# A change to a kernel

A Trainium2 kernel in raw Bass. Each change is traced through the code before it is run; then its result is given, and at the end why.

## The inputs

From the reference program:

~~~python
kernel_name = 'mk_gnn_resnorm_d4_gnn_r16_31a1ea'
~~~

The reference program's inputs, by name, type and shape:

~~~text
x: float32 [3125, 64]
src: int32 [103125]
dst: int32 [103125]
edge_attr_16: float32 [103125, 16]
edge_type_16: int32 [103125]
edge_type_4: int32 [103125]
edge_weight1: float32 [103125, 1]
L0_gnn_We: float32 [16, 64]
L0_gnn_be: float32 [64]
L0_gnn_W1: float32 [64, 64]
L0_gnn_b1: float32 [64]
L0_gnn_W2: float32 [64, 64]
L0_gnn_b2: float32 [64]
L1_gnn_We1: float32 [64, 128]
L1_gnn_as_e1: float32 [8, 16]
L1_gnn_ad_e1: float32 [8, 16]
L1_gnn_b_e1: float32 [128]
L1_gnn_bn1_g: float32 [128]
L1_gnn_bn1_b: float32 [128]
L1_gnn_We2: float32 [128, 256]
L1_gnn_as_e2: float32 [8, 32]
L1_gnn_ad_e2: float32 [8, 32]
L1_gnn_b_e2: float32 [32]
L1_gnn_Wd1: float32 [32, 128]
L1_gnn_as_d1: float32 [8, 16]
L1_gnn_ad_d1: float32 [8, 16]
L1_gnn_b_d1: float32 [128]
L1_gnn_bn2_g: float32 [128]
L1_gnn_bn2_b: float32 [128]
L1_gnn_Wd2: float32 [128, 512]
L1_gnn_as_d2: float32 [8, 64]
L1_gnn_ad_d2: float32 [8, 64]
L1_gnn_b_d2: float32 [64]
L2_gnn_W: float32 [4, 64, 64]
L2_gnn_b: float32 [4, 64]
L2_gnn_w_ih: float32 [192, 64]
L2_gnn_w_hh: float32 [192, 64]
L2_gnn_b_ih: float32 [192]
L2_gnn_b_hh: float32 [192]
L3_gnn_weight: float32 [16, 64, 64]
~~~

## The kernel

This version passes the check below. Parts that the changes do not touch are left out, as marked.

~~~python
from contextlib import ExitStack
import concourse.bass as bass
from concourse import mybir
ALU = mybir.AluOpType
ACT = mybir.ActivationFunctionType
AX = mybir.AxisListType.X
F32 = mybir.dt.float32
I32 = mybir.dt.int32
BF16 = mybir.dt.bfloat16
N, E, D = 3125, 103125, 64
NB = 25
NP = NB * 128
ACW = NP + 128
NS = 31
# ... lines 15 to 17 left out
SP, SL = 116, 896
K = 13
NG = NT // K
BIG = 1.0e30
# ... lines 22 to 24 left out
SW = 128 * NS
# ... lines 26 to 28 left out
SPL = 4064
class Sig:
    def __init__(self, sem, step=1):
        self.sem, self.step, self.sent, self.taken = sem, step, 0, 0
    def one(self):
        self.sent += self.step
        return self.sem, self.step
    def now(self):
        return self.sem, self.sent
    def next(self):
        self.taken += self.step
        return self.sem, self.taken
def build(nc, I, out):
    with ExitStack() as ctx:
        ctx.enter_context(nc.allow_non_contiguous_dma(reason="bias columns"))
        v, a, t, g, s = nc.vector, nc.scalar, nc.tensor, nc.gpsimd, nc.sync
        def sb(name, shape, dt=F32):
            return ctx.enter_context(nc.sbuf_tensor(name, shape, dt))
        def sig(name):
            return Sig(ctx.enter_context(nc.semaphore(name)))
        def dsig(name):
            return Sig(ctx.enter_context(nc.semaphore(name)), 16)
        def dram(name, shape, dt=F32):
            return nc.dram_tensor(name, shape, dt).ap()
        ps = [ctx.enter_context(nc.psum_tensor(f"ps{i}", [128, 512], F32)) for i in range(8)]
        V, A, T = sig("dve_done"), sig("act_done"), sig("pe_done")
        t2v, t2a, a2v = sig("pe_for_dve"), sig("pe_for_act"), sig("act_for_dve")
        const = sig("pool_consts")
        ident = sb("ident", [128, 128])
        iota = sb("iota", [128, 128])
        ones = sb("ones", [1, 128])
# ... lines 60 to 83 left out
        onec = sb("onec", [128, 1])
# ... lines 85 to 88 left out
        relS = small[:, 208:240]
# ... lines 90 to 100 left out
        edge_d = dram("edge_d", (128 * NTP, 8))
        cnt_d = dram("cnt_d", (NS << 21, 1), BF16)
        cnt4 = cnt_d.rearrange("(b p j c) o -> b p (j c o)", b=NS, p=128, c=128)
        key_d = dram("key_d", (SP, SL))
        flag_d = dram("flag_d", (4096, 2))
# ... lines 106 to 111 left out
        ctil = arena[:, 13234:13234 + NT].bitcast(I32)
        et4S = arena[0:SP, 14040:14040 + SL].bitcast(I32)
        krow = [ACC[:, ACW * (1 + j):ACW * (1 + j) + 2 * K * 128] for j in range(2)]
        zero = arena[:, 14950:15750].bitcast(BF16)
        types_in, key_out = dsig("types_in"), dsig("key_out")
        krow_in = [dsig("krow0_in"), dsig("krow1_in")]
        filled, flag0, flagged, counted = dsig("cnt_filled"), dsig("flag_zeroed"), dsig("flagged"), dsig("counted")
        counted_ready = sig("counts_ready")
# ... lines 120 to 126 stand in the diff
            for e in (v, a, t, g, s):
                for x in (V, A, T):
                    if x.sent:
                        e.wait_ge(*x.now())
                for x in (t2v, t2a, a2v):
                    if x.sent:
                        e.wait_ge(*x.now())
        def rv(x):
            return x[:, ::-1]
        HALVES = ((0, 403), (403, NT))
        def vector_scan(dst, src, back, init):
            v.wait_ge(*V.now())
            if back:
                v.tensor_tensor_scan(out=rv(dst), data0=rv(ne[:, :]), data1=rv(src), initial=init,
                                     op0=ALU.mult, op1=ALU.add).then_inc(*V.one())
            else:
                v.tensor_tensor_scan(out=dst, data0=ns[:, :], data1=src, initial=init,
                                     op0=ALU.mult, op1=ALU.add).then_inc(*V.one())
        def vector_carry(ends, back):
# ... lines 146 to 148 left out
            v.tensor_copy(cmp_, ends).then_inc(*V.one())
            mark["ends", back] = V.now()
            v.wait_ge(*t2v.next())
# ... lines 152 to 154 left out
            if back:
                v.tensor_tensor_scan(out=rv(cr[:, 0:SP - 1]), data0=rv(frow[0:1, 1, 1:SP]), data1=rv(er[:, 1:SP]),
                                     initial=0.0, op0=ALU.mult, op1=ALU.add).then_inc(*V.one())
            else:
                v.tensor_tensor_scan(out=cr[:, 1:SP], data0=frow[0:1, 0, 0:SP - 1], data1=er[:, 0:SP - 1],
                                     initial=0.0, op0=ALU.mult, op1=ALU.add).then_inc(*V.one())
            mark["carried", back] = V.now()
            v.wait_ge(*t2v.next())
            v.tensor_copy(res, ps[6][0:SP, 0:1]).then_inc(*V.one())
            return res
        def vector_prep():
            v.memset(ones[:, :], 1.0).then_inc(*V.one())
            v.memset(onec[:, :], 1.0).then_inc(*V.one())
            v.memset(ACC[:, 0:8 * SL], 0.0).then_inc(*V.one())
            v.memset(ACC[:, 8 * SL:8 * SL + 8 * NTP], -BIG).then_inc(*V.one())
# ... lines 170 to 175 left out
            v.tensor_tensor(out=ns[:, :], in0=dstS[:, 1:SL + 1], in1=dstS[:, 0:SL], op=ALU.is_equal).then_inc(*V.one())
            v.tensor_tensor(out=ne[:, :], in0=dstS[:, 1:SL + 1], in1=dstS[:, 2:SL + 2], op=ALU.is_equal).then_inc(*V.one())
# ... lines 178 to 181 left out
            v.wait_ge(*t2v.next())
            for i, (lo, hi) in enumerate(HALVES):
                v.tensor_tensor(out=rel[:, lo:hi], in0=dstT[:, lo:hi], in1=ps[i][:, 0:hi - lo],
                                op=ALU.subtract).then_inc(*V.one())
            v.tensor_reduce(out=cfl[:, 0:1], in_=ns[:, :], axis=AX, op=ALU.min).then_inc(*V.one())
            v.tensor_reduce(out=cfl[:, 1:2], in_=ne[:, :], axis=AX, op=ALU.min).then_inc(*V.one())
            v.wait_ge(*V.now())
            for k in range(2):
                v.tensor_copy(cb[:, 8 * k:8 * k + 8], cfl[:, k:k + 1].to_broadcast([SP, 8])).then_inc(*V.one())
            mark["cb"] = V.now()
            v.wait_ge(*t2v.next())
            v.tensor_copy(frow[:, 0:2, :].rearrange("h a p -> h (a p)"), ps[2][0:8, 0:2 * SP]).then_inc(*V.one())
            v.wait_ge(srcs_in.sem, 16)
            v.tensor_tensor(out=sf, in0=srcS, in1=dstS[:, 1:SL + 1], op=ALU.is_equal).then_inc(*V.one())
# ... lines 196 to 200 left out
            v.tensor_tensor(out=sa_, in0=sa_, in1=sb_, op=ALU.subtract).then_inc(*V.one())
# ... lines 202 to 206 left out
            v.reciprocal(sb_, sb_).then_inc(*V.one())
# ... lines 208 to 212 left out
            for c0, m in ((0, 4), (4, 3)):
                v.wait_ge(*t2v.next())
# ... lines 215 to 221 left out
        def vector_keys():
# ... lines 223 to 225 left out
            v.tensor_tensor(out=k3, in0=d3, in1=d3[:, :, 0:1].to_broadcast([SP, 7, 128]),
                            op=ALU.subtract).then_inc(*V.one())
# ... lines 228 to 282 left out
        def vector_segments(j):
# ... lines 284 to 288 left out
            v.tensor_tensor(out=flags, in0=dseg[b][:, 0:n, 1:129], in1=dseg[b][:, 0:n, 0:128],
                            op=ALU.is_equal).then_inc(*V.one())
            v.wait_ge(*V.now())
            v.tensor_scalar(flags, flags, -1.0, BIG, ALU.add, ALU.mult).then_inc(*V.one())
# ... lines 293 to 306 left out
        def sync_multiplicity(gi):
# ... lines 308 to 312 left out
            if gi % 2 == 0:
# ... lines 314 to 316 left out
                s.dma_start(krow[p % 2], row.partition_broadcast(128)).then_inc(*krow_in[p % 2].one())
                s.dma_start(cnt4[gi // 2][:, 0:2 * HALF * 128].rearrange("p (r c) -> p r c", r=8),
                            zero.unsqueeze(1).to_broadcast([128, 8, 1600])).then_inc(*filled.one())
        def tensor_prep():
            t.wait_ge(*const.now())
            t.wait_ge(*mark["brow"])
            for i, (lo, hi) in enumerate(HALVES):
                mm = t.matmul(ps[i][:, 0:hi - lo], ones[0:1, 0:128], brow[:, lo:hi], start=True, stop=True)
            mm.then_inc(*t2v.one())
            t.wait_ge(*mark["cb"])
            for k in range(2):
                mm = t.transpose(ps[2][0:8, SP * k:SP * (k + 1)], cb[:, 8 * k:8 * k + 8], ident[0:SP, 0:SP])
            mm.then_inc(*t2v.one())
            cmp_, cr = small[0:SP, 236:237], small[0:1, SP:2 * SP]
            for back in (False, True):
                t.wait_ge(*mark["ends", back])
# ... lines 333 to 336 left out
            for c0, m in ((0, 4), (4, 3)):
                for c in range(c0, c0 + m):
                    mm = t.transpose(ps[c0 // 4][:, SP * (c - c0):SP * (c - c0) + SP],
# ... lines 340 to 376 left out
        def vector_add_windows(gi, FA, o, added, banks):
            regs = vector_windows(gi)
            for c, (k0, m) in enumerate(CHUNKS):
                bk = (NC_ * gi + c) % banks
                v.wait_ge(o["mm"].sem, NC_ * gi + c + 1)
                for i in range(m):
# ... lines 383 to 386 left out
                    add = v.tensor_tensor(out=win, in0=win, in1=ps[bk][0:FA, 128 * i:128 * i + 128], op=ALU.add)
# ... lines 388 to 395 left out
                    g.wait_ge(o["mm"].sem, NC_ * (gi - nb + 1))
# ... lines 397 to 404 left out
                v.wait_ge(o["mm"].sem, NC_ * (gi - 1))
# ... lines 406 to 408 left out
        def tensor_products(gi, msg, oh, FA, o, added, banks):
            b = gi % 2
            for c, (k0, m) in enumerate(CHUNKS):
# ... lines 412 to 414 left out
                for i in range(m):
                    mm = t.matmul(ps[u % banks][0:FA, 128 * i:128 * i + 128], msg[:, k0 + i, :], oh[b][:, k0 + i, :],
# ... lines 417 to 461 left out
        def tensor_to_T():
            t.wait_ge(*mark["normed"])
            for j, b0 in enumerate(range(0, NB, 4)):
# ... lines 465 to 467 left out
                for b in range(b0, b0 + nb):
                    mm = t.transpose(ps[j % 4][0:D, 128 * (b - b0):128 * (b - b0) + 128], xn[:, b, :], ident[:, :])
                mm.then_inc(*t2v.one())
        def vector_add_transposed():
            for j, b0 in enumerate(range(0, NB, 8)):
                nb = min(8, NB - b0)
                v.wait_ge(*t2v.next())
# ... lines 475 to 477 left out
        def tensor_add_transposed(src):
            for j, b0 in enumerate(range(0, NB, 8)):
                nb = min(8, NB - b0)
                for b in range(b0, b0 + nb):
                    mm = t.transpose(ps[j % 4][:, D * (b - b0):D * (b - b0) + D], src[0:D, 128 * b:128 * b + 128],
                                     ident[0:D, 0:D])
                mm.then_inc(*t2v.one())
# ... lines 485 to 535 left out
        def scalar_l0():
            a.wait_ge(*mark["l0_ready"])
            for gi in range(NG):
                b, q = gi % 2, gi % GB0
                if gi >= 2:
                    a.wait_ge(o_l0["mm"].sem, NC_ * (gi - 1))
                a.wait_ge(*mark["l0_pre", gi])
                a.activation(mb[b][:, :, 0:64], gb0[q], ACT.Relu).then_inc(*o_l0["msg"].one())
        def tensor_l0():
            t.wait_ge(*w0.now())
            for gi in range(NG):
# ... lines 547 to 550 left out
                for k in range(K):
                    mm = t.matmul(ps[6 + k // 8][:, 64 * (k % 8):64 * (k % 8) + 64], ea[b][:, 128 * k:128 * k + 128],
                                  We, start=True, stop=True)
                mm.then_inc(*eam.one())
# ... lines 555 to 557 left out
        def sync_w0():
            s.dma_start(We[0:16, :], I["L0_gnn_We"][:, :]).then_inc(*w0.one())
            s.dma_start(We[16:17, :], I["L0_gnn_be"].unsqueeze(0)).then_inc(*w0.one())
            s.dma_start(W1, I["L0_gnn_W1"][:, :]).then_inc(*w0.one())
            s.dma_start(W2, I["L0_gnn_W2"][:, :]).then_inc(*w0.one())
            s.dma_start(b1, I["L0_gnn_b1"].unsqueeze(1)).then_inc(*w0.one())
            s.dma_start(b2, I["L0_gnn_b2"].partition_broadcast(128)).then_inc(*w0.one())
# ... lines 565 to 586 left out
        def sync_weights(kin, C, W_in, as_in, ad_in):
            HC = 8 * C
            s.dma_start(wl[0:kin, 0:HC], W_in[:, :]).then_inc(*gat_w.one())
            for o, x in ((512, as_in), (1024, ad_in)):
                s.dma_start(wl[:, o:o + HC], x.rearrange("h c -> (h c)").partition_broadcast(128)).then_inc(*gat_w.one())
        def vector_l0_end():
# ... lines 593 to 596 left out
            v.tensor_tensor(out=cum, in0=cum, in1=deg, op=ALU.subtract).then_inc(*V.one())
            mark["cum"] = V.now()
            v.wait_ge(*t2v.next())
# ... lines 600 to 610 left out
            v.tensor_scalar(fpair[:, :, 1], low[:, :], 0.0, None, ALU.is_equal).then_inc(*V.one())
# ... lines 612 to 614 left out
            for j, b0 in enumerate(range(0, NB, 8)):
                nb = min(8, NB - b0)
                v.wait_ge(*t2v.next())
# ... lines 618 to 621 left out
        def scalar_l0_end():
            for i, (c, w) in enumerate(CHP):
                a.wait_ge(*t2a.next())
                a.activation(xT[0:D, c:c + w], ps[i % 2][0:D, 0:w], ACT.Gelu, bias=b1).then_inc(*A.one())
                mark["gelu", i] = A.now()
        def tensor_l0_end():
# ... lines 628 to 633 left out
            for b in range(NB):
                mm = t.matmul(ps[7][:, b:b + 1], cum[:, 128 * b:128 * b + 128], one64, start=True, stop=True)
            mm.then_inc(*t2v.one())
            t.wait_ge(*mark["gelu", len(CHP) - 1])
            for j, b0 in enumerate(range(0, NB, 8)):
# ... lines 639 to 641 left out
                for b in range(b0, b0 + nb):
                    mm = t.matmul(ps[2 + j % 2][:, D * (b - b0):D * (b - b0) + D], xT[0:D, 128 * b:128 * b + 128], W2,
                                  start=True, stop=True)
                mm.then_inc(*t2v.one())
        EARLY, BESIDE, MERGED, LATE = 25, 48, NS, 24
        def scatter_counts(c0, c1):
            for c in range(c0, c1):
                g.indirect_dma_start(
                    out=cnt_d, out_offset=bass.IndirectOffsetOnAxis(ap=cidx[:, c:c + 1], axis=0),
                    in_=cval[:, c:c + 1], in_offset=None).then_inc(*counted.one())
        def gpsimd_flags():
            g.wait_ge(*flag0.now())
            g.wait_ge(*mark["fslot"])
            for b in range(NB):
                g.indirect_dma_start(
                    out=flag_d, out_offset=bass.IndirectOffsetOnAxis(ap=node[:, b:b + 1], axis=0),
# ... lines 658 to 667 left out
        sync_weights(64, 16, I[L + "We1"], I[L + "as_e1"], I[L + "ad_e1"])
        barrier()
        packed, eT, mxT = sig("gat_packed"), sig("gat_eT"), sig("gat_maxT")
        logit, prob, wready = sig("gat_logit"), sig("gat_prob"), sig("gat_weighted")
        tile_mm, tile_oh, tile_out = sig("gat_tile_mm"), sig("gat_tile_oh"), sig("gat_tile_out")
        lists_g = [dsig("gat_lists0"), dsig("gat_lists1")]
        gat_d, gat_sc, gat_b = (dsig(f"gat_{x}") for x in ("dd", "sc", "bias"))
# ... lines 675 to 681 stand in the diff
        A5 = ACC[:, :].rearrange("p (i n) -> p i n", i=5)
# ... lines 683 to 688 stand in the diff
            s.dma_start(frs, flag_d[0:SPL, 0:1].rearrange("s o -> o s")).then_inc(*flag_in.one())
            s.dma_start(grs, flag_d[0:SPL, 1:2].rearrange("s o -> o s")).then_inc(*flag_in.one())
# ... lines 691 to 701 stand in the diff
                v.tensor_tensor_scan(out=nrow, data0=onec[0:1, 0:1].to_broadcast([1, SPL]), data1=frs, initial=-1.0,
                                     op0=ALU.mult, op1=ALU.add).then_inc(*V.one())
            elif gi == 5:
                v.tensor_tensor(out=frs[:, 0:SPL - 1], in0=frs[:, 0:SPL - 1], in1=grs[:, 1:SPL],
                                op=ALU.add).then_inc(*V.one())
            elif gi == 7:
                v.wait_ge(*V.now())
# ... lines 709 to 718 stand in the diff
            v.wait_ge(*V.now())
            v.tensor_tensor(out=relS[:, 0:NS], in0=relS[:, 0:NS], in1=ps[6][:, 0:NS], op=ALU.subtract).then_inc(*V.one())
            v.wait_ge(*V.now())
        def tensor_slot_nodes():
            t.wait_ge(*tile_out.now())
            for b in range(NS):
                t.matmul(ps[7][:, b:b + 1], nrow[:, 128 * b:128 * b + 128], onec[0:1, 0:1], start=True, stop=True)
            mm = t.matmul(ps[6][:, 0:NS], ones[0:1, 0:128], nrow[:, 0:SW].rearrange("o (b c) -> o b c", c=128)[:, :, 0],
                          start=True, stop=True)
            mm.then_inc(*t2v.one())
        PLANES = {16: (72, 2, 64), 32: (100, 3, 64), 64: (106, 5, 96)}
        BK = (0, 1, 2, 3, 5, 6, 7)
        STORES = ((0, 8), (8, 8), (16, 8), (24, 1))
        def gat(name, kin, C, dst, following, bn):
            HC = 8 * C
            RW = HC + 8
            M, NPL, MX = PLANES[C]
            RS = M * NPL
            mxc = M * (NPL - 1) + MX
            nout = 128 if dst is None else C
# ... lines 739 to 743 left out
            ht = dram(name + "_h", (NP, RW))
            dtb = dram(name + "_d", (NP, 8))
# ... lines 746 to 753 left out
            ini_d = dram(name + "_ini", (896, 8))
            sdt_d = edge_d.rearrange("(e q) h -> e (q h)", e=128)
            layer = "abcd".index(name)
            p0, p1 = EARLY + (BESIDE + MERGED) * layer, NT - BESIDE - MERGED - LATE
            tm0, to0, tq0 = tile_mm.sent, tile_oh.sent, tile_out.sent
            pk0, et0, mx0, lg0, pb0, wr0 = (x.sent for x in (packed, eT, mxT, logit, prob, wready))
            sc_0, sd_0, tn0, to_0, hot0, smm0, sad0 = (
                x.sent for x in (scale_mm, scaled, turned, turn_out, slot_hot, slot_mm, slot_add))
# ... lines 762 to 782 left out
            def vector_table():
                v.wait_ge(*weights)
                v.wait_ge(*V.now())
                for k, vec in ((0, av), (1, dv)):
# ... lines 787 to 789 left out
                    v.tensor_reduce(out=wa[:, 8 * k:8 * k + 8], in_=pr.rearrange("p (h c) -> p h c", h=8),
                                    axis=AX, op=ALU.add).then_inc(*V.one())
                mark["wa"] = V.now()
                v.wait_ge(*t2v.next())
# ... lines 794 to 797 left out
                for i, (b0, n) in enumerate(chunks):
                    if i % 2:
                        v.wait_ge(*t2v.next())
# ... lines 801 to 803 left out
                v.memset(ACC[:, 0:NPL * SPL], 0.0).then_inc(*V.one())
# ... lines 805 to 808 left out
                v.wait_ge(*t2v.next())
# ... lines 810 to 812 left out
            def scalar_table():
                for i, (b0, n) in enumerate(chunks):
                    if i % 2 == 0:
                        a.wait_ge(*t2a.next())
# ... lines 817 to 820 left out
            def tensor_table():
                t.wait_ge(*weights)
                t.wait_ge(*mark["wa"])
                for b in range(NB):
                    mm = t.matmul(ps[4][:, 16 * b:16 * b + 16], xT[0:kin, 128 * b:128 * b + 128], wa,
                                  start=True, stop=True)
                mm.then_inc(*t2v.one())
                for i, (b0, n) in enumerate(chunks):
                    if i >= 7:
                        t.wait_ge(*mark["row_h", i - 7])
                    for b in range(b0, b0 + n):
                        mm = t.matmul(ps[BK[i % 7]][:, HC * (b - b0):HC * (b - b0 + 1)], xT[0:kin, 128 * b:128 * b + 128],
                                      w, start=True, stop=True)
                    mm.then_inc(*(t2v if i % 2 else t2a).one())
# ... lines 835 to 838 left out
                t.transpose(ps[4][:, 448:504], fw[0:56, :], ident[0:56, 0:56]).then_inc(*t2v.one())
# ... lines 840 to 854 left out
            RT = 32 if C == 64 else 48
# ... lines 856 to 881 left out
            def vector_edge_onehot(c, n):
                h, k = half_no[c], c % OHT
                if h >= OHT // 8:
                    v.wait_ge(tile_mm.sem, tm0 + set_of(c - OHT + 7))
                v.tensor_tensor(out=ohr[:, k:k + n, :], in0=count.unsqueeze(1).to_broadcast([128, n, 128]),
                                in1=rel[:, c:c + n].unsqueeze(2).to_broadcast([128, n, 128]),
                                op=ALU.is_equal).then_inc(*tile_oh.one())
# ... lines 889 to 894 left out
            def vector_edge_logits(gi):
# ... lines 896 to 913 left out
                v.tensor_tensor(out=e, in0=e, in1=ml[0:r, :], op=ALU.subtract).then_inc(*logit.one())
            def vector_edge_weights(gi):
# ... lines 916 to 919 left out
                v.tensor_tensor(out=wk, in0=pC[:, 0:8 * n].rearrange("p (k h) -> p k h", h=8),
                                in1=wsT[:, c:c + n].unsqueeze(2).to_broadcast([128, n, 8]), op=ALU.mult).then_inc(*V.one())
# ... lines 922 to 950 left out
            def scalar_exp(gi):
# ... lines 952 to 954 left out
                a.activation(e, e, ACT.Exp).then_inc(*prob.one())
# ... lines 956 to 962 left out
            def scalar_slots(tile, reg):
                last = tile % S == S - 1 or tile == NT - 1
                if tile % S == 0:
                    a.wait_ge(tile_mm.sem, tm0 + set_of(tile))
                    if tile:
                        a.wait_ge(tile_out.sem, tq0 + set_of(tile) - 1)
# ... lines 969 to 972 left out
                if C == 64:
                    a.activation(win[:, 0:4, bass.ds(reg, 128)], pl[0].rearrange("p (i c) -> p i c", c=128),
                                 ACT.Copy)
                    a.activation(win[:, 4, bass.ds(reg, 128)], pl[1], ACT.Copy).then_inc(*(tile_out if last else A).one())
                else:
                    a.activation(win[:, 0:NPL, bass.ds(reg, 128)], pl[0].rearrange("p (i c) -> p i c", c=128),
                                 ACT.Copy).then_inc(*(tile_out if last else A).one())
# ... lines 980 to 991 left out
            def tensor_turn_scores(gi):
# ... lines 993 to 996 left out
                t.transpose(eR[0:8 * n, :], sc[:, b, 0:8 * n], ident[:, :]).then_inc(*eT.one())
            def tensor_turn_back(gi):
# ... lines 999 to 1003 left out
                t.transpose(pC[:, 0:r], et[0:r, b, :], ident[0:r, 0:r]).then_inc(*mxT.one())
            def tensor_tile(tile):
# ... lines 1006 to 1008 left out
                if tile % S == 0 and tile >= R * S:
                    t.wait_ge(tile_out.sem, tq0 + set_of(tile) - R)
                pl, oh = planes(tile), ohr[:, tile % OHT, :]
                for i in range(NPL):
                    o = pl[i // 4][:, 128 * (i % 4):128 * (i % 4) + 128]
                    mm = t.matmul(o, gbr[:, tile % RT, M * i:M * i + M], oh, start=True, stop=True)
                if tile % S == S - 1 or tile == NT - 1:
                    mm.then_inc(*tile_mm.one())
# ... lines 1017 to 1029 left out
            def gpsimd_pass():
                g.wait_ge(*tab.now())
                for gi in range(NGR):
                    c0, n = GR[gi]
                    for c in range(c0, c0 + n):
                        if c >= RT and c % S == 0:
                            g.wait_ge(tile_mm.sem, tm0 + set_of(c - RT))
                        g.indirect_dma_start(
                            out=gbr[:, c % RT, 0:RW], out_offset=None, in_=ht,
                            in_offset=bass.IndirectOffsetOnAxis(ap=srcT[:, c:c + 1], axis=0)).then_inc(*gat_g[gi % 3].one())
                        if layer == 3:
                            scatter_counts(p0 + (p1 - p0) * c // NT, p0 + (p1 - p0) * (c + 1) // NT)
                g.wait_ge(*tile_out.now())
                s0 = p0 if layer < 3 else p1
                scatter_counts(s0, s0 + BESIDE)
            def gpsimd_merge():
                s0 = (p0 if layer < 3 else p1) + BESIDE
                for b in range(NS):
                    g.wait_ge(slot_mm.sem, smm0 + b + 1)
                    scatter_counts(s0 + b, s0 + b + 1)
                if layer == 3:
                    scatter_counts(s0 + NS, NT)
            def sync_pass():
                s.wait_ge(gat_sc.sem, sc0 + 16 * NB)
                s.wait_ge(*tab.now())
                if layer == 0:
                    for x in fseg_out:
                        s.wait_ge(*x.now())
                for gi in range(0, NGR, 2):
# ... lines 1059 to 1065 left out
                    if layer == 0:
                        sync_slot_rows(gi)
            vector_table()
            scalar_table()
            tensor_table()
            sync_table()
            gpsimd_table()
            vector_pass()
            scalar_pass()
# ... lines 1075 to 1133 stand in the diff
                if layer == 0:
                    vector_slot_nodes()
                v.wait_ge(*V.now())
                for j in range(len(CHS) + 1):
                    if j < len(CHS):
                        c, w_ = CHS[j]
                        for i in range(NPL):
                            v.wait_ge(scale_mm.sem, sc_0 + j * NPL + i + 1)
                            x = A5[0:M, NPL - 1 - i, c:c + w_]
                            v.tensor_tensor(out=x, in0=x, in1=ps[(j * NPL + i) % 3][0:M, 0:w_],
                                            op=ALU.mult).then_inc(*scaled.one())
                    for b in blocks(j - 1):
                        if b >= 2:
                            v.wait_ge(slot_mm.sem, smm0 + b - 1)
                        v.tensor_tensor(out=shot[b % 2], in0=iota[:, :], in1=relS[:, b:b + 1].to_broadcast([128, 128]),
                                        op=ALU.is_equal).then_inc(*slot_hot.one())
                        if b:
                            vector_slot_add(b - 1)
                vector_slot_add(NS - 1)
            held = {}
            def vector_slot_add(b):
                if b % 16 == 0:
                    n = min(16, NS - b)
# ... lines 1157 to 1162 left out
                win = nsum[0:nout, bass.ds(held["regs"][b % 16], 128)]
                v.tensor_tensor(out=win, in0=win, in1=ps[5 + b % 2][0:nout, 0:128], op=ALU.add).then_inc(*slot_add.one())
            def scalar_merge():
                for b in range(NS):
                    a.wait_ge(turned.sem, tn0 + b + 1)
                    if b >= 2:
                        a.wait_ge(slot_mm.sem, smm0 + b - 1)
                    a.activation(ybuf[b % 2][:, 0:nout], ps[3 + b % 2][:, 0:nout], ACT.Copy).then_inc(*turn_out.one())
            def tensor_node(b):
                t.wait_ge(turn_out.sem, to_0 + b + 1)
                t.wait_ge(slot_hot.sem, hot0 + b + 1)
                if b >= 2:
                    t.wait_ge(slot_add.sem, sad0 + b - 1)
                t.matmul(ps[5 + b % 2][0:nout, 0:128], ybuf[b % 2][:, 0:nout], shot[b % 2], start=True,
                         stop=True).then_inc(*slot_mm.one())
# ... lines 1178 to 1184 stand in the diff
                        for i in range(NPL):
                            n, p = j * NPL + i, NPL - 1 - i
                            if n >= 3:
                                t.wait_ge(scaled.sem, sd_0 + n - 2)
                            t.matmul(ps[n % 3][0:M, 0:w_], hx[C][:, M * p:M * p + M], den[:, c:c + w_], start=True,
                                     stop=True).then_inc(*scale_mm.one())
                    for b in blocks(j - 1):
                        t.wait_ge(scaled.sem, sd_0 + NPL * j)
                        if b >= 2:
                            t.wait_ge(turn_out.sem, to_0 + b - 1)
                        for i in range(NPL):
                            mm = t.matmul(ps[3 + b % 2][:, 0:nout], A5[0:M, i, 128 * b:128 * b + 128],
                                          sel[C][0:M, nout * i:nout * i + nout], start=(i == 0), stop=(i == NPL - 1))
                        mm.then_inc(*turned.one())
                        if b:
                            tensor_node(b - 1)
                tensor_node(NS - 1)
            def vector_mean():
                if dst is not None:
                    v.wait_ge(gat_b.sem, b0_ + 16)
                    v.wait_ge(*slot_add.now())
                    v.tensor_scalar(dst[0][0:C, 0:NP], nsum[0:C, 0:NP], 0.125, small[0:C, 0:1], ALU.mult,
                                    ALU.add).then_inc(*V.one())
# ... lines 1208 to 1213 stand in the diff
            gpsimd_merge()
            vector_mean()
            for e in (v, a, t, g, s):
                e.wait_ge(*slot_add.now())
            barrier()
        def batchnorm():
            p = small[:, 0:8]
            part = small[:, 16:41]
            x = nsum[:, 0:N]
            o = xT[:, 0:N]
            def vector_bn():
                v.wait_ge(*bn_in.now())
                v.tensor_scalar(x, x, p[:, 0:1], None, ALU.add).then_inc(*V.one())
                v.wait_ge(*V.now())
                v.tensor_reduce(out=part, in_=x.rearrange("p (b n) -> p b n", b=25), axis=AX,
                                op=ALU.add).then_inc(*V.one())
                v.wait_ge(*V.now())
                v.tensor_reduce(out=p[:, 3:4], in_=part, axis=AX, op=ALU.add).then_inc(*V.one())
# ... lines 1232 to 1234 left out
                v.tensor_scalar(x, x, p[:, 3:4], None, ALU.subtract).then_inc(*V.one())
# ... lines 1236 to 1238 left out
                v.tensor_reduce(out=part, in_=o.rearrange("p (b n) -> p b n", b=25), axis=AX,
                                op=ALU.add).then_inc(*V.one())
                v.wait_ge(*V.now())
                v.tensor_reduce(out=p[:, 4:5], in_=part, axis=AX, op=ALU.add).then_inc(*V.one())
# ... lines 1243 to 1245 left out
                v.wait_ge(*a2v.next())
                v.reciprocal(p[:, 5:6], p[:, 5:6]).then_inc(*V.one())
# ... lines 1248 to 1251 left out
            def scalar_bn():
                a.wait_ge(*mark["bn_var"])
                a.activation(p[:, 5:6], p[:, 4:5], ACT.Sqrt).then_inc(*a2v.one())
# ... lines 1255 to 1286 left out
        NR = len(ring)
# ... lines 1288 to 1291 left out
        def sync_l2_prep():
            s.dma_start(wc[0:D, :], I["L2_W"][:, :]).then_inc(*w2.one())
            s.dma_start(wc[D:D + 1, :], I["L2_gnn_b"].rearrange("t e -> (t e)").unsqueeze(0)).then_inc(*w2.one())
# ... lines 1295 to 1314 left out
        def vector_block(b, width, per, base):
            hb, j = block_buffers(width), b % 4
            for i, c in enumerate(range(0, width, 512)):
                if (b + i) % 2:
                    v.wait_ge(*t2v.next())
# ... lines 1320 to 1324 left out
        def scalar_block(b, width, per, base):
            hb, j = block_buffers(width), b % 4
            for i, c in enumerate(range(0, width, 512)):
                if not (b + i) % 2:
                    a.wait_ge(*t2a.next())
# ... lines 1330 to 1334 left out
        def tensor_block(b, wts, kin, width, per):
            for i, c in enumerate(range(0, width, 512)):
# ... lines 1337 to 1340 left out
                t.matmul(ps[bank_of(b, i, per)][:, 0:w], xT[0:kin, 128 * b:128 * b + 128], wts[:, c:c + w], start=True,
                         stop=True).then_inc(*(t2v if (b + i) % 2 else t2a).one())
# ... lines 1343 to 1347 left out
        def vector_gate(i):
# ... lines 1349 to 1354 left out
            v.wait_ge(*a2v.next())
            v.wait_ge(*gate2v.next())
# ... lines 1357 to 1360 left out
            v.wait_ge(*a2v.next())
            v.tensor_tensor(out=h, in0=h, in1=n, op=ALU.subtract).then_inc(*V.one())
# ... lines 1363 to 1367 left out
        def scalar_gate(i):
# ... lines 1369 to 1372 left out
            a.wait_ge(*gate2a.next())
# ... lines 1374 to 1376 left out
            a.activation(z, prz[0:D, 256:256 + w], ACT.Sigmoid, bias=brz[:, 1:2]).then_inc(*a2v.one())
            a.wait_ge(*mark["rn", i])
            a.activation(n, r, ACT.Tanh, bias=bih[:, 2:3]).then_inc(*a2v.one())
        def tensor_gate(i, s0):
# ... lines 1381 to 1384 left out
            t.wait_ge(win_add.sem, s0 + min(2 * i + 1 + REACH, NS))
            if i >= 2:
                t.wait_ge(*mark["rn", i - 2])
            for q, o in ((0, prz[0:D, 0:w]), (1, prz[0:D, 256:256 + w])):
                t.matmul(o, wih[:, 64 * q:64 * q + 64], x, start=True, stop=False)
                mm = t.matmul(o, whh[:, 64 * q:64 * q + 64], h, start=False, stop=True)
            mm.then_inc(*gate2a.one())
# ... lines 1392 to 1486 left out
        def tensor_counts(stp):
            t.wait_ge(row_low.sem, NB * (stp + 1))
            for b in range(NS):
                if b >= 2:
                    t.wait_ge(y_sum.sem, NS * stp + b - 1)
                for h in range(2):
                    u = 2 * (NS * stp + b) + h
                    t.wait_ge(cnt_in[u % NR].sem, 16 * (u // NR + 1))
                    for i in range(HALF):
                        j = HALF * h + i
                        mm = t.matmul(ps[b % 2][:, 0:192], ring[u % NR][:, i, :],
# ... lines 1498 to 1511 left out
        def vector_counts(stp):
            v.memset(acc[0:D, :], 0.0).then_inc(*V.one())
            v.wait_ge(*V.now())
            for b in range(NS + 1):
                if b < NS:
# ... lines 1517 to 1521 left out
                    v.tensor_reduce(out=ysum[b % 2], in_=ps[b % 2][:, 0:192].rearrange("p (k f) -> p f k", k=3),
                                    axis=AX, op=ALU.add).then_inc(*y_sum.one())
# ... lines 1524 to 1666 left out
~~~

## The check

Each version is built for the chip and then run in the instruction-level simulator with its race detector on. The run must end, and the outputs must be finite and agree with the reference within bounds. A version can fail by a data race, a semaphore race, a deadlock, NaN or inf, wrong values, a read of memory that it has not written, or a refusal by the build. The simulator fills memory that was never written with NaN and refuses most reads of bytes that still belong to an earlier tile.

## Change 1, to the kernel above

~~~diff
--- before.py
+++ after.py
@@ -120,7 +120,7 @@
         lists, srcs_in, next_in = dsig("lists_in"), dsig("srcS_in"), dsig("next_in")
         srcT_in = dsig("srcT_in")
         seg_d = dram("seg_d", (NGR, 128, 129))
-        slot_d = dram("slot_d", (3, 4096))
+        slot_d = dram("slot_d", (1, 4352))
         zeroed = dsig("edge_d_zeroed")
         mark = {}
         def barrier():
@@ -675,7 +675,7 @@
         ini_in, ini_out, ini_back = dsig("gat_ini_in"), dsig("gat_ini_out"), dsig("gat_ini_back")
         tab = dsig("gat_table")
         gat_g = [dsig(f"gat_rows{j}") for j in range(3)]
-        slots_in, bn_in = dsig("gat_slots_in"), dsig("bn_in")
+        bn_in = dsig("bn_in")
         flag_in, slot_out = dsig("flag_in"), dsig("slot_out")
         scale_mm, scaled, turned, turn_out = sig("gat_scale_mm"), sig("gat_scaled"), sig("gat_turned"), sig("gat_turn_out")
         slot_hot, slot_mm, slot_add = sig("gat_slot_hot"), sig("gat_slot_mm"), sig("gat_slot_add")
@@ -683,6 +683,11 @@
         CHS = [(c, min(512, SW - c)) for c in range(0, SW, 512)]
         nsum = pool[:, 16300:16300 + ACW]
         frs, grs, nrow = (ACC[0:1, SPL * j:SPL * (j + 1)] for j in (2, 3, 4))
+        QS, CS = 16, SW // 16
+        neg = pool[:, 22045:22045 + CS + 1]
+        neg_in = dsig("neg_in")
+        part_in, share_out = dsig("slot_parts_in"), dsig("shares_out")
+        ends_mm, carry_mm, carried = sig("slot_ends"), sig("slot_carries_mm"), sig("slot_carries")
         def sync_slot_map():
             s.wait_ge(flagged.sem, 16 * NB)
             s.wait_ge(*zeroed.now())
@@ -691,11 +696,13 @@
         def sync_slot_rows(gi):
             if gi == 10:
                 s.wait_ge(*mark["slot_first"])
-                s.dma_start(slot_d[2:3, 0:SPL - 1], frs[:, 1:SPL]).then_inc(*slot_out.one())
-                s.dma_start(slot_d[1:2, 0:SPL], grs).then_inc(*slot_out.one())
+                s.dma_start(slot_d[0:1, 0:SPL], grs).then_inc(*slot_out.one())
             elif gi == 18:
-                s.wait_ge(*mark["slot_cont"])
-                s.dma_start(slot_d[0:1, 0:SPL], frs).then_inc(*slot_out.one())
+                s.wait_ge(*slot_out.now())
+                by_seg = slot_d[0, 0:SW].rearrange("(q c) -> q c", q=QS).unsqueeze(0).to_broadcast([8, QS, CS])
+                s.dma_start(neg[:, 0:CS], by_seg).then_inc(*neg_in.one())
+                ends = slot_d[0, CS:CS + SW].rearrange("(q c) -> q c", q=QS)[:, 0:1].unsqueeze(0).to_broadcast([8, QS, 1])
+                s.dma_start(neg[:, CS:CS + 1], ends).then_inc(*neg_in.one())
         def vector_slot_map(gi):
             if gi == 3:
                 v.wait_ge(flag_in.sem, 32)
@@ -709,10 +716,6 @@
                 v.tensor_copy(winS[:, 0:NS], nrow[:, 0:SW].rearrange("o (b c) -> o b c", c=128)[:, :, 0]).then_inc(*V.one())
                 v.tensor_scalar(grs, frs, -BIG, None, ALU.mult).then_inc(*V.one())
                 mark["slot_first"] = V.now()
-            elif gi == 14:
-                v.wait_ge(slot_out.sem, 32)
-                v.tensor_scalar(frs, frs, -1.0, 1.0, ALU.mult, ALU.add).then_inc(*V.one())
-                mark["slot_cont"] = V.now()
         def vector_slot_nodes():
             v.wait_ge(*t2v.next())
             v.tensor_copy(relS[:, 0:NS], ps[7][:, 0:NS]).then_inc(*V.one())
@@ -1075,59 +1078,104 @@
             tensor_pass()
             sync_pass()
             gpsimd_pass()
-            Z = [pool[:, 4064 * j:4064 * (j + 1)] for j in range(4)]
             ybuf = [pool[:, 19700 + 128 * j:19828 + 128 * j] for j in range(2)]
             shot = [pool[:, 19956 + 128 * j:20084 + 128 * j] for j in range(2)]
-            negS, conS, lastS = Z[0][MX:MX + 8, 0:SW + 1], Z[0][0:8, 0:SW + 1], Z[3][0:8, 0:SW]
             m_, den = A5[MX:MX + 8, NPL - 1, 0:SW], A5[0:8, 0, 0:SW]
-            si0 = slots_in.sent
+            xm, xw, fl, fr, fac = (pool[:, 256 * j:256 * j + CS] for j in range(5))
+            con = pool[:, 1280:1280 + CS + 1]
+            cin, whole = pool[:, 1536:1538], pool[:, 1540:1544]
+            wrow = pool[0:1, 1600:2112].rearrange("o (k p) -> o k p", k=4)
+            crow = pool[0:1, 2112:2112 + 258].rearrange("o (k p) -> o k p", k=2)
+            ps0, em0, cm0, cr0, sh0 = part_in.sent, ends_mm.sent, carry_mm.sent, carried.sent, share_out.sent
+            def segments(x):
+                return x.rearrange("h (q c) -> h q c", q=QS)
             def sync_slots():
-                s.wait_ge(*tile_mm.now())
+                s.wait_ge(*tile_out.now())
                 s.wait_ge(*wready.now())
-                s.wait_ge(*slot_out.now())
-                for j, o in ((1, negS), (0, conS), (2, lastS)):
-                    s.dma_start(o, slot_d[j, 0:o.shape[1]].partition_broadcast(8)).then_inc(*slots_in.one())
+                s.dma_start(xm, segments(m_)).then_inc(*part_in.one())
+                s.dma_start(xw, segments(den)).then_inc(*part_in.one())
                 if dst is not None:
                     s.dma_start(small[0:C, 0:1], dst[1].unsqueeze(1)).then_inc(*gat_b.one())
                 else:
                     for j, x in enumerate(bn):
                         s.dma_start(small[:, j:j + 1], x.unsqueeze(1)).then_inc(*bn_in.one())
                 s.wait_ge(*mark["shares"])
+                s.dma_start(segments(den), xw).then_inc(*share_out.one())
                 if following is not None:
                     sync_weights(*following)
+            def vector_wholes():
+                v.memset(nsum[:, :], 0.0).then_inc(*V.one())
+                v.tensor_scalar(con, neg, 0.0, None, ALU.is_equal).then_inc(*V.one())
+                v.tensor_reduce(out=whole[:, 0:1], in_=neg[:, 0:CS], axis=AX, op=ALU.add).then_inc(*V.one())
+                v.tensor_reduce(out=whole[:, 1:2], in_=neg[:, 1:CS + 1], axis=AX, op=ALU.add).then_inc(*V.one())
+                v.wait_ge(*V.now())
+                v.tensor_scalar(whole[:, 2:4], whole[:, 0:2], 0.0, None, ALU.is_equal).then_inc(*V.one())
+                mark["wholes"] = V.now()
+                v.memset(crow[:, 0, 0:1], 0.0).then_inc(*V.one())
+                v.memset(crow[:, 1, 128:129], 0.0).then_inc(*V.one())
+                v.wait_ge(*t2v.next())
+                v.tensor_copy(wrow, ps[7][0:1, 0:512].rearrange("o (k p) -> o k p", k=4)).then_inc(*V.one())
+            def vector_scans(x, steps, op0, op1, left, right):
+                v.tensor_tensor_scan(out=fl, data0=steps[:, 0:CS], data1=x, initial=left, op0=op0,
+                                     op1=op1).then_inc(*V.one())
+                v.tensor_tensor_scan(out=rv(fr), data0=rv(steps[:, 1:CS + 1]), data1=rv(x), initial=right, op0=op0,
+                                     op1=op1).then_inc(*V.one())
+            def vector_node(k, x, steps, op0, op1, start):
+                vector_scans(x, steps, op0, op1, start, start)
+                mark["ends", k] = V.now()
+                v.wait_ge(ends_mm.sem, em0 + k + 1)
+                v.tensor_tensor_scan(out=crow[:, 0, 1:129], data0=wrow[:, 2 * k, :], data1=ps[5][0:1, 0:128], initial=start,
+                                     op0=op0, op1=op1).then_inc(*V.one())
+                v.tensor_tensor_scan(out=rv(crow[:, 1, 0:128]), data0=rv(wrow[:, 2 * k + 1, :]),
+                                     data1=rv(ps[5][0:1, 128:256]), initial=start, op0=op0, op1=op1).then_inc(*carried.one())
+                v.wait_ge(carry_mm.sem, cm0 + k + 1)
+                v.tensor_copy(cin, ps[6][:, 0:2]).then_inc(*V.one())
+                v.wait_ge(*V.now())
+                vector_scans(x, steps, op0, op1, cin[:, 0:1], cin[:, 1:2])
+                v.wait_ge(*V.now())
             def vector_slots():
-                top, tops, wgt, tot = Z[1][MX:MX + 8, 0:SW], Z[2][MX:MX + 8, 0:SW], Z[1][0:8, 0:SW], Z[2][0:8, 0:SW]
+                v.wait_ge(*tile_mm.now())
                 v.wait_ge(*tile_out.now())
-                v.wait_ge(slots_in.sem, si0 + 48)
-                v.memset(nsum[:, :], 0.0).then_inc(*V.one())
-                v.tensor_tensor_scan(out=top, data0=negS[:, 0:SW], data1=m_, initial=-BIG, op0=ALU.add,
-                                     op1=ALU.max).then_inc(*V.one())
-                v.wait_ge(*V.now())
-                v.tensor_tensor_scan(out=rv(tops), data0=rv(negS[:, 1:SW + 1]), data1=rv(top), initial=-BIG, op0=ALU.add,
-                                     op1=ALU.max).then_inc(*V.one())
-                v.wait_ge(*V.now())
-                v.tensor_tensor(out=m_, in0=m_, in1=tops, op=ALU.subtract).then_inc(*V.one())
+                if layer == 0:
+                    v.wait_ge(*neg_in.now())
+                vector_wholes()
+                v.wait_ge(part_in.sem, ps0 + 32)
+                v.wait_ge(*V.now())
+                vector_node(0, xm, neg, ALU.add, ALU.max, -BIG)
+                v.tensor_tensor(out=fl, in0=fl, in1=fr, op=ALU.max).then_inc(*V.one())
+                v.wait_ge(*V.now())
+                v.tensor_tensor(out=xm, in0=xm, in1=fl, op=ALU.subtract).then_inc(*V.one())
                 mark["slot_x"] = V.now()
                 v.wait_ge(*a2v.next())
-                v.tensor_tensor(out=den, in0=den, in1=wgt, op=ALU.mult).then_inc(*V.one())
-                v.wait_ge(*V.now())
-                v.tensor_tensor_scan(out=tot, data0=conS[:, 0:SW], data1=den, initial=0.0, op0=ALU.mult,
-                                     op1=ALU.add).then_inc(*V.one())
-                v.wait_ge(*V.now())
-                v.tensor_tensor(out=tot, in0=tot, in1=lastS, op=ALU.mult).then_inc(*V.one())
-                v.wait_ge(*V.now())
-                v.tensor_tensor_scan(out=rv(den), data0=rv(conS[:, 1:SW + 1]), data1=rv(tot), initial=0.0, op0=ALU.mult,
-                                     op1=ALU.add).then_inc(*V.one())
-                v.wait_ge(*V.now())
-                v.tensor_scalar(den, den, 1e-16, None, ALU.add).then_inc(*V.one())
-                v.wait_ge(*V.now())
-                v.reciprocal(den, den).then_inc(*V.one())
-                v.wait_ge(*V.now())
-                v.tensor_tensor(out=den, in0=den, in1=wgt, op=ALU.mult).then_inc(*V.one())
+                v.tensor_tensor(out=xw, in0=xw, in1=fac, op=ALU.mult).then_inc(*V.one())
+                v.wait_ge(*V.now())
+                vector_node(1, xw, con, ALU.mult, ALU.add, 0.0)
+                v.tensor_tensor(out=fl, in0=fl, in1=fr, op=ALU.add).then_inc(*V.one())
+                v.wait_ge(*V.now())
+                v.tensor_tensor(out=fl, in0=fl, in1=xw, op=ALU.subtract).then_inc(*V.one())
+                v.wait_ge(*V.now())
+                v.tensor_scalar(fl, fl, 1e-16, None, ALU.add).then_inc(*V.one())
+                v.wait_ge(*V.now())
+                v.reciprocal(fl, fl).then_inc(*V.one())
+                v.wait_ge(*V.now())
+                v.tensor_tensor(out=xw, in0=fl, in1=fac, op=ALU.mult).then_inc(*V.one())
                 mark["shares"] = V.now()
             def scalar_shares():
                 a.wait_ge(*mark["slot_x"])
-                a.activation(Z[1][0:8, 0:SW], m_, ACT.Exp).then_inc(*a2v.one())
+                a.activation(fac, xm, ACT.Exp).then_inc(*a2v.one())
+            def tensor_slots():
+                t.wait_ge(*tile_out.now())
+                t.wait_ge(*mark["wholes"])
+                for k in range(4):
+                    mm = t.transpose(ps[7][0:1, 128 * k:128 * k + 128], whole[:, k:k + 1], ident[:, :])
+                mm.then_inc(*t2v.one())
+                for k in range(2):
+                    t.wait_ge(*mark["ends", k])
+                    t.transpose(ps[5][0:1, 0:128], fl[:, CS - 1:CS], ident[:, :])
+                    t.transpose(ps[5][0:1, 128:256], fr[:, 0:1], ident[:, :]).then_inc(*ends_mm.one())
+                    t.wait_ge(carried.sem, cr0 + k + 1)
+                    t.transpose(ps[6][:, 0:1], crow[:, 0, 0:128], ident[0:1, 0:1])
+                    t.transpose(ps[6][:, 1:2], crow[:, 1, 1:129], ident[0:1, 0:1]).then_inc(*carry_mm.one())
             def blocks(j):
                 return range(4 * j, min(4 * j + 4, NS)) if 0 <= j < len(CHS) else ()
             def vector_merge():
@@ -1178,7 +1226,7 @@
             def tensor_merge_slots():
                 if layer == 0:
                     tensor_slot_nodes()
-                t.wait_ge(*mark["shares"])
+                t.wait_ge(share_out.sem, sh0 + 16)
                 for j in range(len(CHS) + 1):
                     if j < len(CHS):
                         c, w_ = CHS[j]
@@ -1208,6 +1256,7 @@
             vector_slots()
             sync_slots()
             scalar_shares()
+            tensor_slots()
             vector_merge()
             scalar_merge()
             tensor_merge_slots()
~~~

### Trace

1. Hunks in order.
 - `slot_d` changes from (3, 4096) to (1, 4352).
 - `slots_in` is dropped.
 - New: `QS = 16`, `CS = 248`, `neg = pool[:, 22045:22294]`, and the semaphores `neg_in`, `part_in`, `share_out`, `ends_mm`, `carry_mm`, `carried`.
 - `sync_slot_rows`: at gi 10 only `grs` is stored; at gi 18 two loads fill `neg`.
 - `vector_slot_map`: the gi 14 branch and its wait on `slot_out` go.
 - Layer part: the Z planes become `xm, xw, fl, fr, fac, con, cin, whole, wrow, crow` in pool columns 0 to 2370; segments are moved by DMA; `vector_wholes`, `vector_scans`, `vector_node` and `tensor_slots` are new and use ps[5], ps[6], ps[7].
 - `tensor_merge_slots` waits on `share_out` in place of `mark["shares"]`.
 - `tensor_slots()` is called after `scalar_shares()`.

2. Are the `slot_d` bounds and written bytes right? SW = 3968 and CS = 3968/16 = 248. The store writes 0..4063. `by_seg` reads 0..3967. `ends` slices 248..4215, inside 4352, and keeps only elements 248, 496, ..., 3968. All of those are below 4064. The reads follow `s.wait_ge(*slot_out.now())`, which is 16 after the one store. No unwritten read arises here.

3. Do the shapes match? `[8, 16, 248]` has 31744 elements, as has `[128, 248]`; partition 16h+q takes head h, segment q. On the 8-partition SBUF side the later dims step inside the partition, 248 elements per q, so dim 0 alone chooses partitions, as the chip requires. Whether the builder pairs a 3-D pattern with a 2-D one is not shown by the printed lines; the element counts agree.

4. Is the removed gi 14 branch missed? Its wait on `slot_out` at 32 protected `frs` before it was rewritten, and that rewrite is gone too. `mark["slot_cont"]` has no remaining printed user. `nrow`, needed by `tensor_slot_nodes`, was finished at gi 7. In later layers `ACC` is cleared, but the `neg` store was drained by `slot_out.now()` first.

5. Does `neg` survive until layers b, c and d? Its columns are above `nsum` (16300..19627), `ybuf` and `shot` (19700..20211). Layout lines for the gather ring and one-hot buffers are left out, so nothing can be claimed against it.

6. Is `pool` columns 0..2370 free? Vector now waits `tile_mm.now()` and `tile_out.now()` before writing `con` and `whole`; the sync engine waits `tile_out.now()` and `wready.now()` before `xm` and `xw`. `tile_out` is raised after plane products of that set, so the last set's products are done. `fl` and `fr` are then written after both loads: `v.wait_ge(part_in.sem, ps0 + 32)`, with exactly two loads of 16 on it. That full count is met only by both.

7. t2v pairing: `tensor_slots` issues one increment after four transposes to ps[7]; `vector_wholes` takes it. Layer 0's `tensor_slot_nodes` issues the next and `vector_slot_nodes` takes it. Both sides keep the same order. In layers b to d only the first exists.

8. Run `vector_node(0)`. Scans write `fl` and `fr`, and `mark["ends", 0]` is V after them. Tensor transposes the end columns into ps[5][0:1, 0:256], `ends_mm` = em0+1. Vector scans `crow[:,0,1:129]` and reversed `crow[:,1,0:128]`, and the second raises `carried` to cr0+1. Tensor transposes crow 0:128 and 1:129 to ps[6][:, 0:1] and [:, 1:2], and `carry_mm` becomes cm0+1. Vector copies `ps[6][:, 0:2]` to `cin`, waits, and rescans. No cycle is visible.

9. Run k = 1. Tensor waits `mark["ends", 1]`, which follows the k = 0 `cin` copy in V, so ps[5] and ps[6] are free for rewriting. `carried` goes to cr0+2; the two transposes land in ps[6], `carry_mm` = cm0+2. Vector then issues `v.tensor_copy(cin, ps[6][:, 0:2])`. Within `tensor_slots` there is no further trip to wait for that copy.

10. Who uses ps[6] next on Tensor? The next Tensor call is `tensor_merge_slots()`, since `vector_merge` and `scalar_merge` add nothing to that queue. In layer 0 its first act is `tensor_slot_nodes()`. That function starts with `t.wait_ge(*tile_out.now())`, already satisfied, then runs 31 matmuls into ps[7][:, 0:31], then `mm = t.matmul(ps[6][:, 0:NS], ones[0:1, 0:128], ...)`. The new wait `share_out.sem, sh0 + 16` comes only after it.

11. Is the second `cin` copy ordered before that ps[6] matmul by anything else? The copy increments V; the last V value Tensor waited for is `mark["ends", 1]`, earlier than the copy. `carried` at cr0+2 is also earlier, raised by the carry scan before the copy. `carry_mm` orders Tensor before Vector, not the other way. So columns 0:2 of ps[6] are read by Vector and overwritten by Tensor over all 128 partitions with no order. The Trainium skill's PSUM page states that a TensorE write and a VectorE read of one bank and quadrant must be kept apart by a semaphore; the hardware does not arbitrate. The 31 preceding matmuls supply only time.

12. Is ps[7] exposed the same way? The `wrow` copy precedes `mark["ends", 0]` in V, which Tensor awaited. That bank is ordered. The old version used neither ps[6] nor ps[7] between the tile pass and the slot nodes, so the `tile_out` wait was then sufficient.

13. Later reuse: ps[0..2] and ps[5..6] in the merge follow `share_out`, whose store waits `mark["shares"]`, after every `cin` copy. In layers b to d the first Tensor step after `tensor_slots` is that wait, so the fault is confined to layer a.

14. Values: taking each flag sum as 0 or 1, neg is 0 or -1e30, sums reach -2.5e32, finite. The sum of forward and backward scans minus `xw` counts each part once. `crow` edges are 0.0 and the first slot's step depends on flag lines partly unseen; pad-slot flags at 3968 decide head separation and cannot be settled.

15. Weighing: the unordered pair on ps[6] in layer a exists on every schedule for a detector that follows semaphores, and precedes any value comparison. A build refusal over DMA shapes stays possible but unsupported. The forecast is a data race between the k = 1 `cin` copy and the ps[6] matmul of `tensor_slot_nodes`.

Verdict before the run: it fails with a data race (chance of passing: 10 in 100).

### Result

The version failed with a data race.

~~~text
PsumBankConflict: PSUM bank conflict (core 0): PE WRITE(ps6) and the earlier DVE READ(ps6) both use PSUM bank 6, partitions 0-31, and nothing orders them: the earlier instruction is DVE instruction #2676 and engine PE is only synchronized with DVE instructions through #2675.
Prior Instruction I-30050 : DVE TensorCopy wait:S[slot_carries_mm]>=2 out=[dt.float32@pool_set+1536:[[23516, 128], [1, 2]]] in=[dt.float32@ps6_set:[[512, 128], [1, 2]]]  update:S[dve_done]++1
Current Instruction I-30659 :  PE Matmult out=[dt.float32@ps6_set:[[512, 128], [1, 31]]] in=[dt.float32@ACC_set+16256:[[20320, 1], [128, 31]], dt.float32@ones_set:[[128, 1], [1, 128]]] start_tensor_calc=True stop_tensor_calc=True tile_size=(32, 128) tile_position=(0, 0)  update:S[pe_for_dve]++1
~~~

## Trying a fix

Steps 10 and 11 found it. DVE #2676, waiting on `slot_carries_mm` at 2, is the k = 1 `cin` copy; I-30659 is the 31-column ps6 matmul in `tensor_slot_nodes`. PE knows DVE only through #2675. The existing `share_out` wait supplies the order once it comes first.

~~~diff
--- before.py
+++ after.py
@@ -1225,7 +1225,7 @@
                          stop=True).then_inc(*slot_mm.one())
             def tensor_merge_slots():
+                t.wait_ge(share_out.sem, sh0 + 16)
                 if layer == 0:
                     tensor_slot_nodes()
-                t.wait_ge(share_out.sem, sh0 + 16)
                 for j in range(len(CHS) + 1):
                     if j < len(CHS):
~~~

The `share_out` store follows `mark["shares"]`, hence the last `cin` copy, so the ps6 matmul becomes ordered. Neither that store nor Vector's path to it needs the slot-node matmuls, so no cycle arises, and the order on `t2v` is unchanged. The store touches plane 0 of `A5`, while layer a's `nrow` lies in plane 4. Unseen layout around `neg` in layers b to d, and the flag at slot 3968, remain as smaller risks. Chance of passing: 85 in 100.

The patched version passed the check.

The patched version passed; it was not run on a chip. The pass confirms that the order behind `share_out` separates the last `cin` copy from the ps[6] matmul, without a deadlock. The patch cures the fault and keeps the whole change. It orders slightly more than needed: layer a's slot-node matmuls can no longer overlap the share work and its store. A wait on a mark set after that copy would be narrower.

## Why change 1 failed

The deciding rule comes from the message and from the Trainium skill's PSUM page: a TensorE write and a VectorE read of one bank and quadrant need a semaphore between them. `carry_mm` orders the transposes before the copy, but not the copy before the next ps[6] write. Before the change no `cin` copy existed, so the `tile_out` wait was enough.

On a chip an overlap would raise `PSUM_COLLISION` and mostly return wrong data. The 31 preceding ps[7] matmuls probably cover the short copy, but nothing guarantees it (not run).

The trace in hindsight. The forecast was right. Steps 10 and 11 decided it, by listing Tensor's waits before the ps[6] matmul and finding the last one short of the second `cin` copy; the message confirms this.

Step 4 is false in "was finished at gi 7": the scan that writes `nrow` stands in the gi 3 branch, and gi 7 only reads it for `winS`. Its "`neg` store" is the store of `grs` to `slot_d`; `neg` is filled by loads from there.

Step 14's "neg is 0 or -1e30" rested on flag lines left out, since gi 5 adds `grs` to `frs`. Step 5 rested on unseen layout.

The patched version leaves `neg` and the segment loads as they were. Its pass settles, for the build and the simulator on the checked inputs, the shape doubt of step 3, the placement doubt of step 5 and the head-separation doubt of step 14.

To carry over. When a change adds a PSUM access on one engine before an existing block on another engine that uses the same bank and quadrant, list the waits in front of that block. Check that one of them, directly or through another engine, covers the new access itself, not merely the instruction before it.
